# A change to a kernel

A Trainium2 kernel in Tile for eight cores. Each change is traced through the code before it is run; then its result is given, and at the end why.

## The inputs

From the reference program:

~~~python
kernel_name = 'mk_flamingo_gated_d1_seqx_r4_d4dccf'
~~~

The reference program's inputs, by name, type and shape, before any split over the cores:

~~~text
x: bfloat16 [4, 512, 512]
ctx_2048: bfloat16 [4, 1601, 512]
g_xattn: bfloat16 [1]
g_ffn: bfloat16 [1]
L0_ffn_w_gate: bfloat16 [512, 2048]
L0_ffn_w_up: bfloat16 [512, 2048]
L0_ffn_w_down: bfloat16 [2048, 512]
~~~

## The kernel

This version passes the check below.

~~~python
from contextlib import ExitStack
import numpy as np
import ml_dtypes
from concourse import bass, mybir
BF = mybir.dt.bfloat16
F32 = mybir.dt.float32
U16 = mybir.dt.uint16
ALU = mybir.AluOpType
ACT = mybir.ActivationFunctionType
ENG = mybir.EngineType
PSUM = bass.MemoryType.PSUM
SCALE = 1.0 / float(np.sqrt(32.0))
NKC = 13
def input_shard_spec():
    return {
        "x": (("core_a", "core_b"), None, None),
        "ctx_2048": (("core_a", "core_b"), None, None),
    }
def mask_table():
    p = np.arange(128)[:, None]
    pos = np.arange(128)
    loc = (3 - pos // 32) * 32 + pos % 32
    tabs = []
    for par in range(2):
        vis = lambda t: (p <= 2 * t[None, :] + par + 1).astype(np.float32)
        m = [np.tile(vis((loc + 32)[96:]), (1, 4)), np.tile(vis((loc - 32)[:96]), (1, 4)), np.tile(vis((loc - 96)[:32]), (1, 4))]
        tabs.append(np.concatenate(m, 1))
    return np.stack(tabs).astype(ml_dtypes.bfloat16)
def kernel(tc, ins, outs):
    nc = tc.nc
    x, ctx = ins["x"], ins["ctx_2048"]
    wg, wu, wd = ins["L0_ffn_w_gate"], ins["L0_ffn_w_up"], ins["L0_ffn_w_down"]
    out = outs[0]
    pid = nc.partition_id()
    par = nc.snap(pid % 2)
    table = nc.inline_tensor(mask_table(), name="masks")
    eye = nc.inline_tensor(np.eye(128, dtype=np.float32).astype(ml_dtypes.bfloat16), name="eye")
    with ExitStack() as es:
        one = es.enter_context(tc.tile_pool(name="one", bufs=1))
        ppool = es.enter_context(tc.tile_pool(name="pp", bufs=2))
        work = es.enter_context(tc.tile_pool(name="work", bufs=2))
        ps2 = es.enter_context(tc.tile_pool(name="ps2", bufs=2, space=PSUM))
        ps1 = es.enter_context(tc.tile_pool(name="ps1", bufs=1, space=PSUM))
        es.enter_context(tc.manual_schedule(engines={ENG.PE, ENG.Activation, ENG.DVE, ENG.SP}))
        xin = one.tile([128, 2, 2, 512], BF, name="xin")
        xv = x.rearrange("o (b a r two) d -> a r (o b) two d", b=2, a=4, two=2)
        C = one.tile([128, NKC, 512], BF, name="C")
        cv = ctx.rearrange("o s d -> (o s) d")
        ident = one.tile([128, 128], BF, name="ident")
        def load_x(eng, b, a):
            eng.dma_start(out=xin[32 * a:32 * a + 32, b], in_=xv[3 - a][:, b])
        def load_c(eng, a, b):
            eng.dma_start(out=C[:, a:b, :], in_=cv[a * 128:b * 128, :].rearrange("(k p) d -> p k d", p=128))
        load_x(nc.sync, 0, 0)
        load_x(nc.scalar, 0, 1)
        load_x(nc.sync, 0, 2)
        load_x(nc.scalar, 0, 3)
        load_c(nc.sync, 0, 2)
        nc.scalar.dma_start(out=ident[:], in_=eye[:])
        load_c(nc.sync, 2, 4)
        load_c(nc.scalar, 4, 6)
        cst = one.tile([128, 640], BF, name="cst")
        mh = one.tile([128, 1], F32, name="mh")
        nc.gpsimd.memset(mh[:], -0.5)
        zero = one.tile([128, 512], BF, name="zero")
        nc.vector.memset(zero[:], 0.0)
        warm2 = one.tile([128, 2], F32, name="warm2")
        nc.scalar.activation(warm2[:], zero[:, 0:2], ACT.Tanh)
        load_c(nc.sync, 6, 8)
        load_c(nc.sync, 8, 10)
        load_c(nc.sync, 10, 12)
        nc.gpsimd.memset(C[64:128, 12, :], 0.0)
        nc.sync.dma_start(out=C[:65, 12, :], in_=cv[1536:1601, :])
        for a in range(4):
            load_x(nc.sync, 1, a)
        nc.gpsimd.dma_start(out=cst[:], in_=table[:][bass.ds(par, 1)].rearrange("o p f -> (o p) f"))
        gx = one.tile([128, 2], BF, name="gx")
        nc.sync.dma_start(out=gx[:, 0:1], in_=ins["g_xattn"][:].partition_broadcast(128))
        nc.sync.dma_start(out=gx[:, 1:2], in_=ins["g_ffn"][:].partition_broadcast(128))
        Wg = one.tile([128, 4, 2048], BF, name="Wg")
        Wu = one.tile([128, 4, 2048], BF, name="Wu")
        Wd = one.tile([128, 4, 4, 512], BF, name="Wd")
        wgv = wg.rearrange("(k p) i -> p k i", p=128)
        wuv = wu.rearrange("(k p) i -> p k i", p=128)
        wdv = wd.rearrange("(s p c) d -> p s c d", p=128, c=4)
        for s in range(2):
            nc.sync.dma_start(out=Wg[:, 2 * s:2 * s + 2, :], in_=wgv[:, 2 * s:2 * s + 2, :])
            nc.sync.dma_start(out=Wu[:, 2 * s:2 * s + 2, :], in_=wuv[:, 2 * s:2 * s + 2, :])
        for s in range(2):
            nc.sync.dma_start(out=Wd[:, 2 * s:2 * s + 2], in_=wdv[:, 2 * s:2 * s + 2])
        V1 = one.tile([128, NKC, 16, 33], BF, name="V1")
        KT = one.tile([128, 4, NKC * 128], BF, name="KT")
        QT = one.tile([128, 4, 2, 4, 128], BF, name="QT")
        nc.vector.memset(QT[:], 0.0)
        nc.gpsimd.memset(V1[:, 0:12, :, 32:33], 1.0)
        nc.gpsimd.memset(V1[:, 12, :, 32:33], 0.0)
        nc.gpsimd.memset(V1[0:65, 12, :, 32:33], 1.0)
        P12 = [one.tile([128, 4, 128], BF, name=f"P12_{i}") for i in range(2)]
        tg = one.tile([128, 2], F32, name="tg")
        def v1_copy(k0, k1):
            nc.gpsimd.tensor_copy(V1[:, k0:k1, :, 0:32], C[:, k0:k1, :].rearrange("p k (h d) -> p k h d", d=32))
        def rsqrt(v, name):
            ve = work.tile([128, 1], F32, name=name + "e")
            nc.vector.tensor_scalar(out=ve[:], in0=v, scalar1=1e-5, scalar2=None, op0=ALU.add)
            r = work.tile([128, 1], F32, name=name + "r")
            rsqrt.last = nc.gpsimd.tensor_tensor(out=r[:], in0=ve[:], in1=mh[:], op=ALU.pow)
            return r
        def ln1(b):
            st = work.tile([128, 6], F32, name="st")
            mv = work.tile([128, 2], F32, name="mv")
            nc.vector.bn_stats(st[:], xin[:, b, bass.ds(par, 1), :].rearrange("p o d -> p (o d)"))
            nc.vector.bn_aggr(mv[:], st[:])
            r = rsqrt(mv[:, 1:2], f"ln1{b}")
            xn = work.tile([128, 512], BF, name="xn")
            nc.vector.tensor_scalar(out=xn[:], in0=xin[:, b, bass.ds(par, 1), :].rearrange("p o d -> p (o d)"), scalar1=mv[:, 0:1], scalar2=r[:, 0:1],
                                    op0=ALU.subtract, op1=ALU.mult)
            return xn
        def q_transposes(xn):
            tp = ps2.tile([128, 4, 128], BF, name="tp", tag="AV")
            for k in range(4):
                nc.tensor.transpose(tp[:, k, :], xn[:, k * 128:(k + 1) * 128], ident[:])
            return tp
        def k_transposes(i):
            n = min(2, NKC - 2 * i)
            T = ps1.tile([128, 2, 4, 128], BF, name="T", tag="GU"[i % 2])
            for kk in range(n):
                for hc in range(4):
                    nc.tensor.transpose(T[:, kk, hc, :], C[:, 2 * i + kk, hc * 128:(hc + 1) * 128], ident[:])
            return T
        def k_evac(i, T, lo, hi, eng):
            n = min(2, NKC - 2 * i)
            src = T[:, 0:n, lo:hi].rearrange("p k c f -> p c k f")
            dst = KT[:, lo:hi, 2 * i * 128:(2 * i + n) * 128].rearrange("p c (k f) -> p c k f", k=n)
            if eng is nc.scalar:
                nc.scalar.copy(dst, src)
            else:
                eng.tensor_copy(dst, src)
        x1 = [one.tile([128, 512], F32, name=f"x1_{b}") for b in range(2)]
        st2 = [one.tile([128, 4, 6], F32, name=f"st2_{b}") for b in range(2)]
        rc = one.tile([128, 2, 16, 1], F32, name="rc")
        steps = [(b, hc, g) for b in range(2) for hc in range(4) for g in range((10 + 2 * b) // 2)]
        Ptile, AVtile = {}, {}
        def step_scores(t):
            b, hc, g = steps[t]
            last = 8 + 2 * b
            if g == 0:
                Ptile[b, hc] = ppool.tile([128, 12, 512], BF, name="P")
            P = Ptile[b, hc]
            S = ps2.tile([128, 2, 512], F32, name="S", tag="S")
            for h in range(2):
                k = 2 * g + h
                if k <= last:
                    nc.tensor.matmul(S[:, h, :], KT[:, hc, k * 128:(k + 1) * 128], QT[:, hc, b].rearrange("p j q -> p (j q)"),
                                     start=True, stop=True)
                else:
                    nc.tensor.matmul(S[:, h, 0:384], KT[:, hc, k * 128:(k + 1) * 128], QT[:, hc, b, :, 0:96],
                                     start=True, stop=True, skip_group_check=True)
                    nc.tensor.matmul(S[:, h, 384:512], KT[:, hc, (k + 1) * 128:(k + 2) * 128], QT[:, hc, b, :, 0:32],
                                     start=True, stop=True, skip_group_check=True)
            nc.scalar.activation(P[:, 2 * g:2 * g + 2, :], S[:], ACT.Exp, scale=SCALE)
            if 2 * g == last:
                pa = P[:, last].rearrange("p (h q) -> p h q", h=4)[:, :, 96:128]
                nc.vector.tensor_tensor(out=pa, in0=pa, in1=cst[:, 0:128].rearrange("p (h q) -> p h q", h=4), op=ALU.mult)
                pb = P[:, last + 1, 0:384]
                nc.vector.tensor_tensor(out=pb, in0=pb, in1=cst[:, 128:512], op=ALU.mult)
                z = P12[hc % 2]
                nc.vector.tensor_tensor(out=z[:, :, 0:32], in0=P[:, last + 1, 384:512].rearrange("p (h q) -> p h q", h=4),
                                        in1=cst[:, 512:640].rearrange("p (h q) -> p h q", h=4), op=ALU.mult)
        def step_values(t):
            b, hc, g = steps[t]
            last = 8 + 2 * b
            if g == 0:
                AVtile[b, hc] = ps2.tile([128, 4, 33], F32, name="AV")
            AV, P, z = AVtile[b, hc], Ptile[b, hc], P12[hc % 2]
            for k in (2 * g, 2 * g + 1) if 2 * g < last else (last, last + 1, last + 2):
                for hh in range(4):
                    n = 128
                    if k <= last:
                        lhs = P[:, k, hh * 128:(hh + 1) * 128]
                    elif k == last + 1:
                        lhs, n = P[:, k, hh * 96:(hh + 1) * 96], 96
                    else:
                        lhs = z[:, hh, :]
                    nc.tensor.matmul(AV[0:n, hh, :], lhs, V1[:, k, hc * 4 + hh, :], start=(k == 0 and hh == 0),
                                     stop=(k == last + 2), skip_group_check=True)
            if 2 * g == last:
                r = rc[:, b, hc * 4:hc * 4 + 4]
                nc.vector.reciprocal(r, AV[:, :, 32:33])
                o1 = work.tile([128, 4, 32], F32, name="o1")
                nc.vector.tensor_tensor(out=o1[:], in0=AV[:, :, 0:32], in1=r.to_broadcast([128, 4, 32]), op=ALU.mult)
                sl = slice(hc * 128, (hc + 1) * 128)
                nc.vector.scalar_tensor_tensor(out=x1[b][:, sl], in0=o1[:].rearrange("p h d -> p (h d)"), scalar=tg[:, 0:1],
                                               in1=xin[:, b, bass.ds(par, 1), sl].rearrange("p o d -> p (o d)"), op0=ALU.mult, op1=ALU.add)
                nc.vector.bn_stats(st2[b][:, hc, :], x1[b][:, sl])
        hT, hs = {}, {}
        def ffn_in(b):
            m2 = work.tile([128, 2], F32, name="m2")
            nc.vector.bn_aggr(m2[:], st2[b][:])
            r2 = rsqrt(m2[:, 1:2], "ln2")
            h2 = work.tile([128, 512], BF, name="h2")
            nc.vector.tensor_scalar(out=h2[:], in0=x1[b][:], scalar1=m2[:, 0:1], scalar2=r2[:, 0:1],
                                    op0=ALU.subtract, op1=ALU.mult)
            return h2
        def ffn_transpose(b, h2):
            tp = ps1.tile([128, 4, 128], BF, name="tp2", tag="G")
            for k in range(4):
                nc.tensor.transpose(tp[:, k, :], h2[:, k * 128:(k + 1) * 128], ident[:])
            hT[b] = work.tile([128, 4, 128], BF, name="hT")
            nc.vector.tensor_copy(hT[b][:], tp[:])
            hs[b] = work.tile([128, 4, 4, 128], BF, name="hs")
        def gate_up(b, s, wide, post):
            if wide:
                GU = ps2.tile([128, 2, 4, 128], F32, name="GU", tag="S")
                G, U = GU[:, 0], GU[:, 1]
            else:
                G = ps1.tile([128, 4, 128], F32, name="G", tag="G")[:]
                U = ps1.tile([128, 4, 128], F32, name="U", tag="U")[:]
            h = work.tile([128, 4, 128], BF, name="h")
            a = work.tile([128, 4, 128], BF, name="a")
            a1 = work.tile([128, 4, 128], F32, name="a1")
            th = work.tile([128, 4, 128], BF, name="th")
            M = work.tile([128, 2, 128], BF, name="M")
            m = work.tile([128, 2, 128], BF, name="m")
            t1 = work.tile([128, 2, 128], BF, name="t1")
            th2 = work.tile([128, 1, 128], BF, name="th2")
            ge = work.tile([128, 4, 128], BF, name="ge")
            silu = b == 1
            def p0():
                if silu:
                    nc.scalar.activation(a1[:], G, ACT.Silu)
                else:
                    nc.scalar.activation(th[:], G, ACT.Tanh, scale=0.5)
            def p1():
                if not silu:
                    nc.vector.scalar_tensor_tensor(out=a1[:], in0=th[:], scalar=1.0, in1=G, op0=ALU.add, op1=ALU.mult)
            def p2():
                nc.vector.tensor_tensor(out=h[:], in0=a1[:], in1=U, op=ALU.mult)
                if silu:
                    nc.scalar.activation(a[:], h[:], ACT.Abs)
                else:
                    nc.vector.tensor_scalar(out=a[:].bitcast(U16), in0=h[:].bitcast(U16), scalar1=0x7FFF, scalar2=None, op0=ALU.bitwise_and)
            def p3():
                nc.vector.tensor_tensor(out=M[:], in0=a[:, 0:2, :], in1=a[:, 2:4, :], op=ALU.max)
                nc.vector.tensor_tensor(out=m[:], in0=a[:, 0:2, :], in1=a[:, 2:4, :], op=ALU.min)
                nc.vector.tensor_tensor(out=t1[:, 0, :], in0=M[:, 0, :], in1=M[:, 1, :], op=ALU.min)
                nc.vector.tensor_tensor(out=t1[:, 1, :], in0=m[:, 0, :], in1=m[:, 1, :], op=ALU.max)
                nc.vector.tensor_tensor(out=th2[:, 0, :], in0=t1[:, 0, :], in1=t1[:, 1, :], op=ALU.max)
            def p4():
                nc.vector.tensor_tensor(out=ge[:], in0=a[:], in1=th2[:].to_broadcast([128, 4, 128]), op=ALU.is_ge)
                nc.vector.tensor_tensor(out=hs[b][:, s], in0=ge[:], in1=h[:], op=ALU.mult)
            for ps, W in ((G, Wg), (U, Wu)):
                for c in range(4):
                    for k in range(4):
                        nc.tensor.matmul(ps[:, c, :], W[:, k, 512 * s + c:512 * s + 512:4], hT[b][:, k, :],
                                         start=(k == 0), stop=(k == 3), skip_group_check=True)
                    if c == 3:
                        if W is Wg:
                            post("g", p0, p1)
                        else:
                            post("u", p2, p3, p4)
                    yield
        def down(b, Y, s, lo, hi):
            for c in range(4):
                nc.tensor.matmul(Y[:, lo:hi], hs[b][:, s, c, :], Wd[:, s, c, lo:hi], start=(s == 0 and c == 0), stop=(s == 3 and c == 3))
        def send(res, n, name):
            every = one.tile([128, 8, n], BF, name="every" + name)
            with tc.collective(replica_groups=[list(range(8))], shared_outs=[every[:]], sems=1) as cc:
                inc = cc.remote_dma_broadcast_einops(every[:], res, remote_sem=cc.sems[0], repeat="R p f -> S p R f")
                cc.wait_inc(cc.sems[0], inc, acquire=[every[:]])
            return every
        def store(b, every, lo, hi):
            ov = out.rearrange("b (g a r two) d -> g a r b two d", g=2, a=4, two=2)
            for a in range(4):
                src = every[32 * a:32 * a + 32, :, 0:hi - lo].rearrange("p (b t) d -> p b t d", t=2)
                if hi - lo == 512:
                    nc.sync.dma_start(out=ov[b, 3 - a].rearrange("r b t d -> r b (t d)"), in_=src.rearrange("p b t d -> p b (t d)"))
                else:
                    for t, eng in enumerate((nc.sync, nc.scalar)):
                        eng.dma_start(out=ov[b, 3 - a][:, :, t, lo:hi], in_=src[:, :, t, :])
        wp = ps1.tile([128, 4, 128], F32, name="wp", tag="U")
        for i in range(12):
            nc.tensor.matmul(wp[:].rearrange("p a b -> p (a b)"), zero[:, 0:128], zero[:], start=True, stop=True)
        xn0 = ln1(0)
        ins0 = rsqrt.last.ins
        T = k_transposes(0)
        k_evac(0, T, 0, 1, nc.scalar)
        tp = q_transposes(xn0)
        for j in range(4):
            r = slice(32 * j, 32 * j + 32)
            nc.vector.tensor_copy(QT[r, 0, 0, j, :], tp[r, 0])
        step_scores(0)
        T1 = k_transposes(1)
        k_evac(1, T1, 0, 1, nc.vector)
        step_scores(1)
        k_evac(1, T1, 1, 4, nc.vector)
        k_evac(0, T, 1, 4, nc.vector)
        with tc.issue_after(ins0):
            for i in range(7):
                v1_copy(2 * i, min(2 * i + 2, NKC))
                if i == 3:
                    for q in P12:
                        nc.gpsimd.memset(q[:], 0.0)
        T2 = k_transposes(2)
        k_evac(2, T2, 0, 4, nc.vector)
        for j in range(4):
            r = slice(32 * j, 32 * j + 32)
            nc.vector.tensor_copy(QT[r, 1:4, 0, j, :], tp[r, 1:4])
        n = len(steps)
        late = None
        filler = iter(())
        h2 = {}
        agenda = {}
        now = [0]
        def post(kind, *fs):
            t = now[0]
            if kind == "g":
                agenda.setdefault(t + 1, []).append(fs[0])
                agenda.setdefault(t + 2, []).append(fs[1])
            else:
                for i, f in enumerate(fs):
                    agenda.setdefault(t + 2 + i, []).append(f)
        credit = 0.0
        for t in range(n):
            now[0] = t
            for f in agenda.pop(t, []):
                f()
            if t + 3 <= 6:
                Tn = k_transposes(t + 3)
                k_evac(t + 3, Tn, 0, 4, nc.vector)
            if t + 2 < n:
                step_scores(t + 2)
            if late is not None:
                step_values(late)
                late = None
            b, hc, g = steps[t]
            if 2 * g == 8 + 2 * b:
                late = t
            else:
                step_values(t)
            if t == 3:
                nc.scalar.activation(tg[:], gx[:], ACT.Tanh)
                nc.vector.tensor_scalar(out=tg[:, 1:2], in0=tg[:, 1:2], scalar1=0.5, scalar2=None, op0=ALU.mult)
            if t == 5:
                xn1 = ln1(1)
            if t == 7:
                tp = q_transposes(xn1)
                for j in range(4):
                    r = slice(32 * j, 32 * j + 32)
                    nc.vector.tensor_copy(QT[r, :, 1, j, :], tp[r])
            if t == 21:
                h2[0] = ffn_in(0)
            if t == 23:
                ffn_transpose(0, h2[0])
                def fill0():
                    for s in range(4):
                        yield from gate_up(0, s, False, post)
                filler = fill0()
            if t >= 24:
                credit += 1.35
                while credit >= 1:
                    next(filler, None)
                    credit -= 1
        now[0] = n
        step_values(late)
        for f in agenda.pop(n, []):
            f()
        for _ in filler:
            pass
        h2[1] = ffn_in(1)
        for t in sorted(agenda):
            for f in agenda[t]:
                f()
        Y0 = ps2.tile([128, 512], F32, name="Y0", tag="AV")
        for s in range(3):
            down(0, Y0, s, 0, 512)
        ffn_transpose(1, h2[1])
        down(0, Y0, 3, 0, 512)
        res0 = one.tile([128, 512], BF, name="res0")
        nc.vector.scalar_tensor_tensor(out=res0[:], in0=Y0[:], scalar=tg[:, 1:2], in1=x1[0][:], op0=ALU.mult, op1=ALU.add)
        ev0 = send(res0[:], 512, "0")
        store(0, ev0, 0, 512)
        nc.vector.tensor_scalar(out=tg[:, 1:2], in0=tg[:, 1:2], scalar1=2.0, scalar2=None, op0=ALU.mult)
        held = []
        def post1(kind, *fs):
            fs[0]()
            if kind == "u":
                for f in held:
                    f()
                held[:] = [fs[2]]
                fs[1]()
        for s in range(4):
            for _ in gate_up(1, s, True, post1):
                pass
        held[0]()
        Y1 = [ps2.tile([128, 512], F32, name=f"Y1{i}", tag="AV") for i in range(2)]
        for q in range(4):
            for i in range(2):
                down(1, Y1[i], q, 256 * i, 256 * i + 256)
        res1 = one.tile([128, 2, 256], BF, name="res1")
        for i in range(2):
            sl = slice(256 * i, 256 * i + 256)
            nc.vector.scalar_tensor_tensor(out=res1[:, i], in0=Y1[i][:, sl], scalar=tg[:, 1:2], in1=x1[1][:, sl], op0=ALU.mult, op1=ALU.add)
            ev = send(res1[:, i], 256, f"1{i}")
            store(1, ev, 256 * i, 256 * i + 256)
~~~

## The check

Each version is built for the chip and then run in the instruction-level simulator with its race detector on. The run must end, and the outputs must be finite and agree with the reference within bounds. A version can fail by a data race, a semaphore race, a deadlock, NaN or inf, wrong values, a read of memory that it has not written, or a refusal by the build. The simulator fills memory that was never written with NaN and refuses most reads of bytes that still belong to an earlier tile. Tile gives a tile its slot at its first write; tiles of one tag take their slots in the order in which the code first writes them, while other ready work may be reordered; a deadlock over slots is found when the kernel is built.

## Change 1, to the kernel above

~~~diff
--- before.py
+++ after.py
@@ -277,34 +277,31 @@
                 else:
                     for t, eng in enumerate((nc.sync, nc.scalar)):
                         eng.dma_start(out=ov[b, 3 - a][:, :, t, lo:hi], in_=src[:, :, t, :])
-        wp = ps1.tile([128, 4, 128], F32, name="wp", tag="U")
-        for i in range(12):
-            nc.tensor.matmul(wp[:].rearrange("p a b -> p (a b)"), zero[:, 0:128], zero[:], start=True, stop=True)
+        wp = ps2.tile([128, 512], F32, name="wp", tag="S")
+        for i in range(10):
+            nc.tensor.matmul(wp[:], zero[:, 0:128], zero[:], start=True, stop=True)
         xn0 = ln1(0)
         ins0 = rsqrt.last.ins
-        T = k_transposes(0)
-        k_evac(0, T, 0, 1, nc.scalar)
+        T = [k_transposes(0), k_transposes(1)]
+        k_evac(0, T[0], 0, 1, nc.scalar)
+        k_evac(0, T[0], 1, 4, nc.scalar)
+        k_evac(1, T[1], 0, 1, nc.vector)
+        k_evac(1, T[1], 1, 4, nc.scalar)
         tp = q_transposes(xn0)
         for j in range(4):
             r = slice(32 * j, 32 * j + 32)
             nc.vector.tensor_copy(QT[r, 0, 0, j, :], tp[r, 0])
+        T2 = k_transposes(2)
         step_scores(0)
-        T1 = k_transposes(1)
-        k_evac(1, T1, 0, 1, nc.vector)
         step_scores(1)
-        k_evac(1, T1, 1, 4, nc.vector)
-        k_evac(0, T, 1, 4, nc.vector)
+        k_evac(2, T2, 0, 1, nc.vector)
+        k_evac(2, T2, 1, 4, nc.vector)
         with tc.issue_after(ins0):
             for i in range(7):
                 v1_copy(2 * i, min(2 * i + 2, NKC))
                 if i == 3:
                     for q in P12:
                         nc.gpsimd.memset(q[:], 0.0)
-        T2 = k_transposes(2)
-        k_evac(2, T2, 0, 4, nc.vector)
-        for j in range(4):
-            r = slice(32 * j, 32 * j + 32)
-            nc.vector.tensor_copy(QT[r, 1:4, 0, j, :], tp[r, 1:4])
         n = len(steps)
         late = None
         filler = iter(())
@@ -324,11 +321,16 @@
             now[0] = t
             for f in agenda.pop(t, []):
                 f()
+            if t + 2 < n:
+                step_scores(t + 2)
             if t + 3 <= 6:
                 Tn = k_transposes(t + 3)
-                k_evac(t + 3, Tn, 0, 4, nc.vector)
-            if t + 2 < n:
-                step_scores(t + 2)
+                k_evac(t + 3, Tn, 0, 1, nc.vector)
+                k_evac(t + 3, Tn, 1, 4, nc.vector)
+            if t == 0:
+                for j in range(4):
+                    r = slice(32 * j, 32 * j + 32)
+                    nc.vector.tensor_copy(QT[r, 1:4, 0, j, :], tp[r, 1:4])
             if late is not None:
                 step_values(late)
                 late = None
@@ -340,9 +342,9 @@
             if t == 3:
                 nc.scalar.activation(tg[:], gx[:], ACT.Tanh)
                 nc.vector.tensor_scalar(out=tg[:, 1:2], in0=tg[:, 1:2], scalar1=0.5, scalar2=None, op0=ALU.mult)
-            if t == 5:
+            if t == 6:
                 xn1 = ln1(1)
-            if t == 7:
+            if t == 10:
                 tp = q_transposes(xn1)
                 for j in range(4):
                     r = slice(32 * j, 32 * j + 32)
~~~

### Trace

1. The hunks in order.
 - Hunk 1a: `wp` moves from `ps1` tag "U" to `ps2` tag "S", as one flat [128, 512] F32 tile, with 10 warm-up matmuls instead of 12.
 - Hunk 1b: `k_transposes(0)` and `k_transposes(1)` run together (tags "G" and "U"). `T[0]` is evacuated by ScalarE alone, `T[1]` by VectorE for hc 0 and ScalarE for hc 1:4.
 - Hunk 1c: `T2` is transposed before `step_scores(0)`, and its evacuation is split 0:1 and 1:4 on VectorE after `step_scores(1)`. The copy of QT for hc 1:4 leaves the prologue.
 - Hunk 2: inside the loop `step_scores(t + 2)` goes ahead of `k_transposes(t + 3)` and its evacuation, which is split in two. The QT 1:4 copies run at t == 0.
 - Hunk 3: `ln1(1)` moves from t == 5 to 6, and `q_transposes(xn1)` from t == 7 to 10.

2. Warm-up tile. `wp` has 512 fp32 per partition, 2 KiB, one bank. Tag "S" holds tiles [128, 2, 512] F32, two banks each, so with bufs=2 it takes four banks. Tag "AV" takes two, "G" and "U" one each, so the total is 8 of 8, unchanged. `zero` is written by `nc.vector.memset(zero[:], 0.0)` before. Nothing reads `wp`; its slot is free after the last warm-up matmul. S of step 0 takes the other slot and S of step 1 takes wp's, both after it on TensorE. Closed.

3. Prologue transposes. Could the slots of "G" and "U" deadlock? T[0] is the first G tile, T[1] the first U tile, and T2 the second G tile, so T2 waits for both ScalarE copies of T[0]. TensorE order is warm-up, T[0], T[1], q transposes, T2, scores 0, scores 1. ScalarE order is copies of T[0], the copy of T[1] 1:4, then Exp of score 0. On TensorE the copies need only transposes that precede T2. VectorE reaches the T[1] copy after `ln1(0)`, which needs only the load of x and GpSimd's pow. There is no cycle.

4. Two engines read T[1], whose bank is one of 2 KiB (2*4*128 bf16). The Trainium skill warns that ScalarE and VectorE reading the same bank and quadrant at once collide. T[1] is one tile, and Tile serializes same-bank accesses by two engines within a tensor, so `k_evac(1, T[1], 0, 1, nc.vector)` and `k_evac(1, T[1], 1, 4, nc.scalar)` are ordered. Closed.

5. KT contents before the loop. `k_evac(i, ...)` writes chunks 2i and 2i+1, as `KT[:, lo:hi, 2 * i * 128:(2 * i + n) * 128]`. After the prologue, i = 0, 1, 2 give chunks 0 to 5, all four hc. `step_scores(0)` reads chunks 0, 1 at hc 0 and `step_scores(1)` chunks 2, 3 at hc 0. Both are written earlier in the text, along with `QT[r, 0, 0, j, :]` for hc 0. Closed.

6. QT 1:4. Step 5 is the first with hc = 1 (`(10 + 2*0)//2` = 5 steps per hc). Its scores are issued at t = 3 as `step_scores(5)`. The copies at t = 0 precede. `tp` keeps its AV slot until then; the AV tile of (0, 0) takes the second slot. AV of (0, 1) first appears at t = 5, after tp's readers. Closed.

7. The swapped loop order. Do the scores of step t + 2 still find every KT chunk they read?
 - t = 0: `step_scores(2)`, g = 2, reads chunks 4, 5, written by i = 2 in the prologue. Then i = 3 writes 6, 7.
 - t = 1: `step_scores(3)` reads chunks 6, 7, written. Then i = 4 writes 8, 9.
 - t = 2: `step_scores(4)`, b = 0, hc = 0, g = 4, `last` = 8. For h = 0, k = 8: chunk 8, written. For h = 1, k = 9 > last, so the else branch runs: `KT[:, hc, k * 128:(k + 1) * 128]` is chunk 9, written, and `KT[:, hc, (k + 1) * 128:(k + 2) * 128]` is chunk 10.
 - Chunk 10 belongs to i = 5, `k_transposes(t + 3)` at t = 2, which now follows `step_scores(t + 2)`.
 In the earlier order i = 5 was evacuated in that same trip before the scores, so the chunk existed. The question is whether anything else writes KT chunk 10. `KT = one.tile(...)` has no memset; only `k_evac` writes it, and only i = 5 covers columns 1280 to 1407.

8. Could the dependency tracker turn the order round? Dependencies follow the order in which accesses are traced: the matmul's read comes first and the evacuation's write second, which is a write-after-read. The matmul therefore runs before the write. Moreover TensorE's stream holds the scores of step 4 ahead of the transposes for i = 5 under `manual_schedule`. No schedule gives chunk 10 to that matmul.

9. What the read yields. KT is a single-buffer tile in pool `one`, whose bytes had no earlier tile that shared its slot, so the refusal for an earlier tile's bytes does not apply. The bytes carry the NaN fill. The matmul with `QT[:, hc, b, :, 0:32]` writes `S[:, 1, 384:512]` as NaN on all 128 partitions, since the stationary operand is NaN in every row and column. `nc.scalar.activation(P[...], S[:], ACT.Exp, scale=SCALE)` carries NaN into `P[:, 9, 384:512]`. The mask multiplication `out=z[:, :, 0:32]` does not remove it: NaN times 0 is NaN. `step_values(4)` at t = 5 feeds `z` as lhs for k = 10, so AV rows 0 to 31 are NaN, then `x1[0]`, `st2` and the result of batch 0.

10. Later steps. Step 9 (hc = 1, scores at t = 7) reads chunk 10, long written at t = 2. For b = 1, `last` = 10 reads chunk 12, from i = 6 at t = 3; the first such step is 25. Only step 4 suffers.

11. Hunk 3. At t = 10, `step_values(9)` and `step_values(10)` precede `q_transposes(xn1)`. AV(0,1) ends in the first and its VectorE readers are already traced, so `tp` takes that slot; AV(0,3) at t = 15 takes that of `tp` after its QT copies. `QT[:, :, 1]` is first read by `step_scores(20)` at t = 18. Closed.

12. Weighing. The unwritten chunk 10 is met on every schedule, by the matmul of step 4. No earlier fault was found: slots, banks and queues of the other hunks close. Its root is an unwritten read; KT as a tile is already partly written, so what makes it visible is the NaN fill passing through the matmul and Exp. The forecast is a failure by NaN, with G the nearest alternative naming.

Verdict before the run: it produces NaN or inf (chance of passing: 3 in 100).

### Result

The version read memory that it had not written, or went out of bounds.

~~~text
concourse.bass_interp.WorkerFailure: Worker process crashed during simulation: 1 (exit code 1), 2 (exit code 1), 3 (exit code 1), 4 (exit code 1), 5 (exit code 1), 6 (exit code 1), 7 (exit code 1), 8 (exit code 1)
Worker 1 raised RuntimeError: Attempt to read data for sbuf tensor KT_175 (id: 18) accessed memory that's uninitialized
(The other workers' errors are in this exception's `raised`, and on stderr.)
~~~

## Trying a fix

Step 7 found this fault: the message's uninitialized `KT_175` (id 18) is `KT`, whose likely culprit is chunk 10, read by `step_scores(4)` at t = 2 before i = 5 fills it. Repair: run `k_transposes` one pair further ahead, keeping scores first on every trip.

~~~diff
--- before.py
+++ after.py
@@ -297,4 +297,7 @@
         k_evac(2, T2, 0, 1, nc.vector)
         k_evac(2, T2, 1, 4, nc.vector)
+        T3 = k_transposes(3)
+        k_evac(3, T3, 0, 1, nc.vector)
+        k_evac(3, T3, 1, 4, nc.vector)
         with tc.issue_after(ins0):
             for i in range(7):
@@ -324,8 +327,8 @@
             if t + 2 < n:
                 step_scores(t + 2)
-            if t + 3 <= 6:
-                Tn = k_transposes(t + 3)
-                k_evac(t + 3, Tn, 0, 1, nc.vector)
-                k_evac(t + 3, Tn, 1, 4, nc.vector)
+            if t + 4 <= 6:
+                Tn = k_transposes(t + 4)
+                k_evac(t + 4, Tn, 0, 1, nc.vector)
+                k_evac(t + 4, Tn, 1, 4, nc.vector)
             if t == 0:
                 for j in range(4):
~~~

The prologue now fills chunks 0 to 7, t = 0 adds 8 and 9, t = 1 adds 10 and 11, so `step_scores(4)` finds chunk 10 at t = 2; chunk 12 follows there. The third tile of tags G and U together, T3, takes U after both copies of `T[1]`, which wait for nothing later on TensorE. No space is added. A second fault hidden in the moved `ln1(1)` or `q_transposes(xn1)` is the remaining, small risk. Chance of passing: 90 in 100.

The patched version passed the check.

The run confirms that the uninitialized read is gone; the patched version was not run on a chip. The patch cures the fault and keeps scores first on every trip. It gives up a shorter prologue: pair 3 now precedes `step_scores(2)` on TensorE. Scores come first only within a trip: on TensorE pairs 3 to 6 again precede the scores of steps 2 to 5, as in the passing kernel, though the fault needs only pair 5 before step 4. By the code, issuing pair 5 early, at t == 1 after pair 4, would also serve (not run). Of "the third tile of tags G and U together, T3": it is the fourth, and the second under U.

## Why change 1 failed

The deciding rule, that the simulator refuses a matmul's read of unwritten SBUF bytes, comes from the message. The passing kernel was protected because its loop ran `k_transposes(t + 3)` and `k_evac` before `step_scores(t + 2)`.

By the code a chip would be harmed (not run): the matmul would take stale SBUF bytes as keys, and the mask keeps some of those scores.

The trace in hindsight. The cause was right, the forecast form was not: the run stopped at the read itself and no NaN was reported. Step 7 decided the cause.

Step 9 is false where "The bytes carry the NaN fill" leads to NaN in S, P and `x1[0]`: the simulator raised on the uninitialized access, so nothing flowed on. Its "the result of batch 0" is also wrong: the kernel's `b` is a half of the sequence, the `g` of `out.rearrange("b (g a r two) d -> g a r b two d", ...)`, not a batch. Step 12 is false in "what makes it visible is the NaN fill passing through the matmul and Exp" and in "a failure by NaN"; the refused read of KT made it visible.

The recounts of later steps in step 10 (9 and 25) and in step 11 (20 at t = 18) hold. The patched version, which passed, supports the closure of the other hunks in the simulator, though no run tested any of them alone.

To carry over. When a loop body is reordered so that a consumer runs ahead of a producer, list the chunks read by each trip, including a k + 1 special branch such as the last group, against the chunks written so far; a matmul's read of unwritten SBUF stops the simulator at the read rather than surfacing later as NaN.
